# A change to a kernel

A Trainium2 kernel in raw Bass. Each change is traced through the code before it is run; then its result is given, and at the end why.

## The inputs

From the reference program:

~~~python
kernel_name = 'mk_xattn_ffn_d4_seqx_r4_e49ff5'
~~~

The reference program's inputs, by name, type and shape:

~~~text
x: float32 [8, 256, 256]
ctx_2048: float32 [8, 256, 512]
mask_BxS2_if0: int32 [8, 256]
mask_BxS2_fk1: float32 [8, 256]
L0_xattn_W_in: float32 [256, 256]
L0_xattn_b_in: float32 [256]
L0_xattn_g_res: float32 [256]
L0_xattn_g_init: float32 [512]
L0_ffn_g_info: float32 [12, 2, 256]
L0_ffn_W_qkv: float32 [256, 768]
L0_ffn_W_proj: float32 [256, 256]
L0_ffn_b_proj: float32 [256]
L1_xattn_w_qkv: float32 [768, 256]
L1_xattn_w_proj: float32 [256, 256]
L1_xattn_b_proj: float32 [256]
L1_ffn_router_w: float32 [8, 256]
L1_ffn_w1: float32 [256, 3072]
L1_ffn_w2: float32 [3072, 256]
L2_xattn_Wq: float32 [256, 1024]
L2_xattn_Wkv: float32 [512, 2048]
L2_xattn_null_kv: float32 [2, 64]
L2_xattn_Wout: float32 [1024, 256]
L2_xattn_ln_scale: float32 [256]
L2_xattn_ln_bias: float32 [256]
L2_ffn_k0: bool [512, 1024]
L2_ffn_k1: bool [1024, 1024]
L2_ffn_k2: bool [1024, 256]
L2_ffn_s0: float32 []
L2_ffn_s1: float32 []
L2_ffn_s2: float32 []
L3_xattn_W_src: float32 [512, 512]
L3_xattn_b_src: float32 [512]
L3_xattn_W_tgt: float32 [256, 256]
L3_xattn_b_tgt: float32 [256]
L3_xattn_W_out: float32 [256, 512]
L3_xattn_b_out: float32 [256]
L3_ffn_in_proj_w: float32 [768, 256]
L3_ffn_in_proj_b: float32 [768]
L3_ffn_out_proj_w: float32 [256, 256]
L3_ffn_out_proj_b: float32 [256]
L3_ffn_ln1_g: float32 [256]
L3_ffn_ln1_b: float32 [256]
L3_ffn_ln2_g: float32 [256]
L3_ffn_ln2_b: float32 [256]
L3_ffn_wg: float32 [256, 8]
L3_ffn_w1: float32 [8, 256, 1024]
L3_ffn_b1: float32 [8, 1024]
L3_ffn_w2: float32 [8, 1024, 256]
L3_ffn_b2: float32 [8, 256]
~~~

## The kernel

This version passes the check below. Parts that the changes do not touch are left out, as marked.

~~~python
from contextlib import ExitStack
import math
import numpy as np
import concourse.bass as bass
from concourse import mybir
STAGES = 8
F32 = mybir.dt.float32
BF16 = mybir.dt.bfloat16
I32 = mybir.dt.int32
U32 = mybir.dt.uint32
U8 = mybir.dt.uint8
ALU = mybir.AluOpType
ACT = mybir.ActivationFunctionType
AX = mybir.AxisListType
ds = bass.ds
B, N, D = 8, 256, 256
T = B * N
P = 128
KD = D // P
GT = 512
NG = T // GT
# ... lines 22 to 28 left out
def shape_constants():
# ... lines 30 to 32 left out
    parts["ident"] = (p == f)
# ... lines 34 to 47 left out
    parts["iota8"] = np.broadcast_to(np.arange(8)[None, :], (P, 8))
# ... lines 49 to 54 left out
CONST_AT, _ = shape_constants()
CONST_COLS = sum(n for _, n in CONST_AT.values())
class Program:
    pass
def feature_rows(w):
    return w.rearrange("(k p) m -> p k m", p=P)
def build(nc, A, out):
    top = ExitStack()
    with top:
        g = Program()
        g.nc, g.A = nc, A
        def sb(name, shape, dt=F32, ctx=top):
            return ctx.enter_context(nc.sbuf_tensor(name, shape, dt))
        g.used = []
        def sem(name):
            s = nc.alloc_semaphore(name=name)
            g.used.append(s)
            return s
# ... lines 73 to 76 left out
        g.sb, g.sem = sb, sem
        g.bank = [top.enter_context(nc.psum_tensor(f"bank{i}", [P, 512], F32)) for i in range(8)]
        g.X = sb("X", [P, KD, T])
        g.XN = sb("XN", [P, KD, T])
# ... lines 81 to 84 left out
        g.ln_cent = sb("ln_cent", [P, 2, KD, GT])
        g.ln_sq = sb("ln_sq", [P, 2, KD, GT])
        g.ln_std = sb("ln_std", [P, 2, 4])
        g.ln_rstd = sb("ln_rstd", [P, 2, 4])
        g.ln_rm = sb("ln_rm", [P, 2, 3, 4])
        g.hold = sb("hold", [P, 1])
        g.pool_hold = sb("pool_hold", [P, 1])
        g.onesb = sb("onesb", [P, P], BF16)
        start_phase(g)
        if STAGES >= 1:
            depool_layer(g)
            end_layer()
        if STAGES >= 2:
            register_attention_layer(g)
            end_layer()
        if STAGES >= 3:
# ... lines 101 to 107 stand in the diff
            null_attention_layer(g)
            end_layer()
        if STAGES >= 6:
            layer_norm_phase(g, "n2f")
            sign_ffn_layer(g)
            end_layer()
        if STAGES >= 7:
            masked_attention_layer(g)
            end_layer()
        if STAGES >= 8:
            position_attention_layer(g)
            end_layer()
        store_phase(g, out)
def hold_pool(g, po):
    return po.tensor_tensor(g.pool_hold[:], g.eps5[:], g.eps6[:], ALU.add)
def start_phase(g):
    nc = g.nc
    loaded = g.sem("start_loaded")
    g.made = made = nc.alloc_semaphore(name="start_made")
    with nc.Block() as block:
        @block.sync
        def _(sp):
            sp.dma_start(g.cst[:], g.A["const"]).then_inc(loaded, 16)
            sp.dma_start(g.X[:], feature_rows(g.A["x"])).then_inc(loaded, 16)
            sp.wait_ge(loaded, 32)
        @block.vector
        def _(v):
            v.memset(g.eps5[:], EPS).then_inc(made, 1)
            v.memset(g.eps6[:], 1e-6).then_inc(made, 1)
            v.memset(g.onesb[:], 1.0).then_inc(made, 1)
def store_phase(g, out):
    nc = g.nc
    stored = g.sem("stored")
    with nc.Block() as block:
        @block.sync
        def _(sp):
            sp.dma_start(feature_rows(out), g.X[:]).then_inc(stored, 16)
            sp.wait_ge(stored, 16)
def layer_norm_phase(g, tag, src=None, dst=None, gain=None, shift=None, resid=None, rms_gain=None, eps=None,
                     prefetch=None, prepare=None, by_position=False):
    nc = g.nc
    src = g.X if src is None else src
    dst = g.XN if dst is None else dst
    eps = g.eps5 if eps is None else eps
    ident, mean = g.c("ident"), g.c("mean")
    names = ["mean_ready", "centred", "squared", "var_ready", "std_ready", "rstd_ready", "spread", "normed"]
    S = Program()
    (S.mean_ready, S.centred, S.squared, S.var_ready, S.std_ready, S.rstd_ready, S.spread, S.normed) = (
        g.sem(f"{tag}_{n}") for n in names)
    rm = g.sem(f"{tag}_rms_step")
    rmstd = g.sem(f"{tag}_rms_std")
    written = g.sem(f"{tag}_written")
    with nc.Block() as block:
        if prefetch is not None:
            @block.sync
            def _(sp):
                prefetch(sp)
        if prepare is not None:
            @block.gpsimd
            def _(po):
                prepare(po)
        @block.tensor
        def _(pe):
            with pe.Fori(0, NG // 2) as pair:
                gi = 2 * pair
                for j in range(2):
                    for k in range(KD):
                        mm = pe.matmul(g.bank[j][:], mean, src[:, k, ds((gi + j) * GT, GT)],
                                       start=(k == 0), stop=(k == KD - 1))
                    mm.then_inc(S.mean_ready, 1)
                for j in range(2):
                    pe.wait_ge(S.squared, gi + j + 1)
# ... lines 180 to 184 left out
                for j in range(2):
# ... lines 186 to 189 left out
                    mm.then_inc(S.spread, 1)
        @block.scalar
        def _(act):
            with act.Fori(0, NG // 2) as pair:
                gi = 2 * pair
                for j in range(2):
                    act.wait_ge(S.centred, gi + j + 1)
                    act.activation(g.ln_sq[:, j], g.ln_cent[:, j], ACT.Square).then_inc(S.squared, 1)
# ... lines 198 to 206 left out
        def _(v):
            with v.Fori(0, NG // 2) as pair:
# ... lines 209 to 214 left out
                for j in range(2):
                    v.wait_ge(S.std_ready, gi + j + 1)
                    if rms_gain is None:
                        v.reciprocal(g.ln_rstd[:, j], g.ln_std[:, j]).then_inc(S.rstd_ready, 1)
                    else:
                        v.reciprocal(g.ln_std[:, j], g.ln_std[:, j]).then_inc(rm, 1)
# ... lines 221 to 226 left out
                        v.reciprocal(g.ln_rm[:, j, 1], g.ln_rm[:, j, 1]).then_inc(S.normed, 1)
# ... lines 228 to 231 left out
                for j in range(2):
                    v.wait_ge(S.spread, gi + j + 1)
                    for k in range(KD):
# ... lines 235 to 246 left out
                        else:
                            done = v.scalar_tensor_tensor(g.ln_sq[:, j, k], g.ln_cent[:, j, k], gain[:, k:k + 1],
                                                          g.bank[4 + j][:], ALU.mult, ALU.mult)
                            done.then_inc(S.normed, 1)
# ... lines 251 to 258 left out
def depool_layer(g):
    nc, A = g.nc, g.A
    ident, iota, chan = g.c("ident"), g.c("iota"), g.c("chan")
    with ExitStack() as ctx:
        sb = lambda n, s, dt=F32: g.sb("dp_" + n, s, dt, ctx)
# ... lines 264 to 278 left out
        loaded, s1, tr, ct, cp = (g.sem("dp_" + n) for n in ("loaded", "step", "turned", "hits", "plugs"))
        with nc.Block() as block:
            @block.sync
            def _(sp):
                sp.dma_start(lens[:], A["mask_BxS2_if0"]).then_inc(loaded, 16)
                sp.dma_start(W[:], feature_rows(A["L0_xattn_W_in"])).then_inc(loaded, 16)
                sp.dma_start(bias[:], A["L0_xattn_b_in_col"]).then_inc(loaded, 16)
                sp.dma_start(gres[:], A["L0_xattn_g_res_col"]).then_inc(loaded, 16)
                sp.dma_start(ginit[:], A["L0_xattn_g_init"][0:D].unsqueeze(0).to_broadcast([P, D])).then_inc(loaded, 16)
                sp.wait_ge(loaded, 80)
            @block.tensor
            def _(pe):
                pe.wait_ge(s1, 6)
                for c in range(2):
                    mm = pe.transpose(g.bank[0][:, c * B:(c + 1) * B], ends[:, c * P:(c + 1) * P], ident[0:B, 0:B])
                mm.then_inc(tr, 1)
                with pe.Fori(0, B) as b:
                    pe.wait_ge(ct, 2 * b + 2)
                    for c in range(2):
                        mm = pe.matmul(g.bank[1][:, 0:N], g.onesb[:], hit[:, c], start=(c == 0), stop=(c == 1))
                    mm.then_inc(tr, 1)
            @block.vector
            def _(v):
# ... lines 302 to 305 left out
                v.tensor_tensor_scan(ends[:], lensf[:], zeros[0:B], 0.0, ALU.add, ALU.add).then_inc(s1, 1)
                v.wait_ge(s1, 3)
                v.tensor_scalar(ends[:], ends[:], -1.0, None, ALU.add).then_inc(s1, 1)
# ... lines 309 to 311 left out
                v.tensor_tensor(ends[:], ends[:], wrap[:], ALU.add).then_inc(s1, 1)
# ... lines 313 to 315 left out
                with v.Fori(0, B) as b:
                    v.tensor_copy(col[:].unsqueeze(2), endsT[:, :, ds(b, 1)]).then_inc(cp, 1)
                    v.wait_ge(cp, 4 * b + 1)
                    for c in range(2):
                        v.tensor_scalar(hit[:, c], iota, col[:, c:c + 1], None, ALU.is_equal).then_inc(ct, 1)
                    v.wait_ge(tr, b + 2)
                    v.tensor_scalar(bnd[:], g.bank[1][:, 0:N], 1.0, None, ALU.min).then_inc(cp, 1)
                    v.wait_ge(cp, 4 * b + 2)
                    v.tensor_tensor_scan(count[:], bnd[:], zeros[:], 0.0, ALU.add, ALU.add).then_inc(cp, 1)
                    v.wait_ge(cp, 4 * b + 3)
                    v.tensor_scalar(plug[:, ds(b * N, N)], count[:], -1.0, 0.0, ALU.add, ALU.max).then_inc(cp, 1)
                    v.wait_ge(cp, 4 * b + 4)
# ... lines 328 to 336 left out
        ld = [g.sem(f"dq_loaded{j}") for j in range(2)]
        aged, dec, sums, std, rec, us, mm2, done = (g.sem("dq_" + n) for n in (
            "aged", "decayed", "sums", "std", "rec", "patches", "out_ready", "group_done"))
        with nc.Block() as block:
            @block.sync
            def _(sp):
                def load(gi, j):
                    sp.dma_start(cx[:, j], A["ctx_tok"][ds(gi * GT, GT), :].rearrange("(t p) d -> p t d", p=P))\
                      .then_inc(ld[j], 16)
                load(0, 0)
                load(1, 1)
                with sp.Fori(0, NG // 2 - 1) as pair:
                    gi = 2 * pair
                    for j in range(2):
                        sp.wait_ge(done, gi + j + 1)
                        load(gi + j + 2, j)
            @block.scalar
            def _(act):
                with act.Fori(0, NG // 2) as pair:
                    g0 = 2 * pair
                    for j in range(2):
# ... lines 358 to 362 left out
                        act.activation(rs[:], ss[:], ACT.Sqrt, scale=1.0 / DC, bias=g.eps5[:]).then_inc(std, 1)
                        act.wait_ge(aged, 4 * gi + 4)
                        act.activation(gd[:], age[:], ACT.Exp, scale=-DT, bias=0.0).then_inc(dec, 1)
                        act.wait_ge(done, gi + 1)
            @block.vector
            def _(v):
                with v.Fori(0, NG // 2) as pair:
                    g0 = 2 * pair
                    for j in range(2):
                        gi = g0 + j
                        pl = plug[:, ds(gi * GT, GT)]
                        for c in range(2):
                            v.tensor_scalar(age[:, c], pl, chan[:, 2 + c:3 + c], 0.0, ALU.add, ALU.max).then_inc(aged, 1)
# ... lines 376 to 378 left out
                        v.reciprocal(rs[:], rs[:]).then_inc(rec, 1)
# ... lines 380 to 390 left out
                        o.then_inc(done, 1)
                        v.wait_ge(done, gi + 1)
            @block.tensor
            def _(pe):
                with pe.Fori(0, NG) as gi:
# ... lines 396 to 406 left out
                    pe.wait_ge(done, gi + 1)
def attention_stream(g, ctx, tag, heads, dh, groups, keys, front, front_at, q_of, k_of, v_of, slot_of, project, finish,
                     wl, n_weights, mask=None, own_keys=False, load=None, n_loads=0, load_after=None, null=None, reg=None):
    nc = g.nc
    ident = g.c("ident")
# ... lines 412 to 424 left out
    sb = lambda n, s, dt=F32: g.sb(f"{tag}_{n}", s, dt, ctx)
# ... lines 426 to 431 left out
    spreadS = sb("spread", [P, 2, 512])
    outT = sb("outT", [P, OC, N])
    (scored, maxed, exped, turned, copied_v, copied_a, ready, freed_v, freed_a, valued, inverted, widened, scaled) = (
        g.sem(f"{tag}_{n}") for n in ("scored", "maxed", "exped", "turned", "copied_by_vector", "copied_by_scalar",
                                      "shared_ready", "freed_by_vector", "freed_by_scalar", "valued", "inverted",
                                      "widened", "scaled"))
    ld = [g.sem(f"{tag}_loaded{j}") for j in range(2)] if n_loads else None
    S = [g.bank[u] for u in range(4)]
# ... lines 440 to 443 left out
    if null is not None:
# ... lines 445 to 448 left out
        null_taken, null_scaled = g.sem(tag + "_null_taken"), g.sem(tag + "_null_scaled")
    if reg is not None:
        RN = 16 * REG
        rq0 = sb("rq0", [P, KD, REG])
        rq = sb("rq", [P, KD, 16, REG])
        rp = sb("rp", [RN, N])
# ... lines 455 to 491 left out
    for n, use in enumerate(order):
# ... lines 493 to 497 left out
    def wait_front(eng, b):
        for who in "va":
            taken = [("front", b, k) for k in range(len(front)) if front[k][0] == who]
# ... lines 501 to 505 left out
    with nc.Block() as block:
        @block.sync
        def _(sp):
            if n_loads:
                for b in range(B):
                    if b >= 2:
                        load_after(sp, b - 2, ready, ready_at, valued, R)
                    for d in load(sp, b):
                        d.then_inc(ld[b % 2], 16)
            sp.wait_ge(wl, 16 * n_weights)
# ... lines 516 to 529 left out
        def _(pe):
# ... lines 531 to 552 left out
            def turn(n, f):
                fill = FILLS * n + f
                last = f if NB == 4 else 2 * f + 1
                pe.wait_ge(exped, 4 * n + last + 1)
                if fill >= 2:
                    pe.wait_ge(copied_v if f % 2 == 0 else copied_a, (fill - 2) // 2 + 1)
                for j in range(4):
                    u, blk = (f, j) if NB == 4 else (2 * f + j // 2, j % 2)
                    c0 = (blk // KC) * keys + (blk % KC) * P
                    mm = pe.transpose(TB[f % 2][:, j * P:(j + 1) * P], prob[:, n % 2, u, c0:c0 + P], ident)
                mm.then_inc(turned, 1)
# ... lines 564 to 586 left out
            def shared(use):
# ... lines 588 to 596 left out
                elif use[0] == "spread":
# ... lines 598 to 600 left out
                    for m in range(2):
                        for i in range(2):
                            mm = pe.matmul(bank[:, m * N + i * P:m * N + (i + 1) * P],
                                           wide[:, f % 2, i, m * hc:(m + 1) * hc].rearrange("p h d -> p (h d)"),
                                           ident, start=True, stop=True)
# ... lines 606 to 741 left out
        def _(v):
            v.wait_ge(wl, 16 * n_weights)
            def maxima(n, u):
                v.wait_ge(scored, 4 * n + u + 1)
                v.tensor_reduce(nmax[:, n % 2, u], S[u][:, 0:W].rearrange("p (h k) -> p h k", h=per),
                                AX.X, ALU.max, negate=True).then_inc(maxed, 1)
            def copy_turned(n, f):
                v.wait_ge(turned, FILLS * n + f + 1)
                o = pT[:, n // 2 % 2, 4 * f:4 * f + 4, n % 2] if GA == 4 else pT[:, n % 2, :, f]
                v.tensor_copy(o, TB[f % 2][:].rearrange("p (j q) -> p j q", j=4)).then_inc(copied_v, 1)
            def invert(f):
                v.wait_ge(exped, 4 * RF * (f + 1))
                v.reciprocal(inv[:, f % 2], sums[:, f % 2]).then_inc(inverted, 1)
# ... lines 755 to 766 left out
            def scale(f):
                b, fb = divmod(f, FB)
                v.wait_ge(valued, RF // VR * (f + 1))
                wait_freed(v, ("spread", f))
                v.tensor_tensor(outT[:, 2 * fb:2 * fb + 2].rearrange("p m q -> p (m q)"), O[:], spreadS[:, f % 2],
                                ALU.mult).then_inc(scaled, 1)
                if reg is not None:
                    wait_freed(v, ("reg", b, 3))
                    v.wait_ge(scaled, 2 * f + 1)
                    v.tensor_tensor(outT[:, :, 0:REG], outT[:, :, 0:REG], rout[:], ALU.add).then_inc(scaled, 1)
            def reg_queries(b):
                wait_front(v, b)
                v.tensor_tensor(rq0[:], reg["q"](0, b), reg["q"](1, b), ALU.add).then_inc(reg_made, 1)
# ... lines 780 to 784 left out
            def shared(use):
                bank = shared_bank(use)
                if use[0] == "reg" and use[2] == 0:
                    v.wait_ge(ready, ready_at[use])
                    v.tensor_reduce(rst[:, 0:1], bank[0:RN, 0:N], AX.X, ALU.max, negate=True).then_inc(reg_maxed, 1)
# ... lines 790 to 806 left out
                if use[0] == "reg" and use[2] == 1:
                    v.wait_ge(freed_a, freed_at[("reg", use[1], 0)])
                    v.reciprocal(rst[:, 2:3], rst[:, 1:2]).then_inc(reg_inverted, 1)
# ... lines 810 to 843 left out
def register_attention_layer(g):
    nc, A = g.nc, g.A
    with ExitStack() as ctx:
        sb = lambda n, s, dt=F32: g.sb("ra_" + n, s, dt, ctx)
# ... lines 848 to 850 left out
        wl, wp = g.sem("rs_weights"), g.sem("ra_weights")
        qm = sb("qm", [P, T], BF16)
        km = sb("km", [P, B, 2, N], BF16)
        with ExitStack() as inner:
            ib = lambda n, s, dt=F32: g.sb("rs_" + n, s, dt, inner)
            info = ib("info", [P, KD])
            def prefetch(sp):
                sp.dma_start(Wqkv[:], feature_rows(A["L0_ffn_W_qkv"])).then_inc(wl, 16)
                sp.dma_start(info[:], A["L0_info_col"]).then_inc(wl, 16)
                sp.dma_start(Wp[:], feature_rows(A["L0_ffn_W_proj"])).then_inc(wp, 16)
                sp.dma_start(bias[:], A["L0_ffn_b_proj_col"]).then_inc(wp, 16)
# ... lines 862 to 875 left out
            ga, gb, qp, qc, q2s, dt, ns, rs, rt, mn, smp, fin, sent = (g.sem("rs_" + n) for n in (
                "info_step", "info_product", "q_product", "q_copied", "q_squared", "dots", "norms", "inverse",
                "ratio", "mean_product", "sim_copied", "class_step", "rows_sent"))
            with nc.Block() as block:
                @block.sync
                def _(sp):
                    sp.wait_ge(fin, 15)
                    for r in [32 * quad + c for quad in range(4) for c in range(2)]:
                        sp.dma_start(qm[r:r + 1, :], rows[:, r % 32].rearrange("p b n -> p (b n)")).then_inc(sent, 16)
                        sp.dma_start(km[r:r + 1], krows[:, r % 32]).then_inc(sent, 16)
                    sp.wait_ge(sent, 16 * 16)
# ... lines 887 to 913 left out
                def _(act):
                    act.wait_ge(gb, 1)
                    act.activation(gn[:, 0:1], g.bank[7][0:16, 0:1], ACT.Sqrt).then_inc(ga, 1)
                    with act.Fori(0, NG) as gi:
                        act.wait_ge(qc, gi + 1)
                        for m in range(KD):
                            a = act.activation(q2[:, m], q[:, m], ACT.Square)
                        a.then_inc(q2s, 1)
                        act.wait_ge(dt, 2 * gi + 2)
                        act.activation(nr[:], g.bank[3][0:16, :], ACT.Sqrt).then_inc(ns, 1)
                        act.wait_ge(smp, gi + 1)
                @block.vector
                def _(v):
# ... lines 927 to 933 left out
                    v.reciprocal(gn[:, 1:2], gn[:, 0:1]).then_inc(ga, 1)
                    v.wait_ge(ga, 6)
                    with v.Fori(0, NG) as gi:
# ... lines 937 to 941 left out
                        v.reciprocal(nr[:], nr[:]).then_inc(rs, 1)
# ... lines 943 to 957 left out
                    v.reciprocal(span[:], span[:]).then_inc(fin, 1)
# ... lines 959 to 966 left out
                    v.tensor_scalar(rows[:, 1], pos[:], -1.0, 1.0, ALU.mult, ALU.add).then_inc(fin, 1)
# ... lines 968 to 979 left out
        made, cleared = g.sem("ra_made"), g.sem("ra_cleared")
        with nc.Block() as block:
            @block.vector
            def _(v):
                v.memset(rmask[:], 1.0).then_inc(made, 1)
                v.wait_ge(made, 1)
                v.memset(rmask[0:1], 0.0).then_inc(made, 1)
            @block.gpsimd
            def _(po):
                po.memset(vz[:], 0.0).then_inc(cleared, 1)
# ... lines 990 to 1016 left out
def add_to_stream(g, bias):
    def finish(v, bank, b):
        for m in range(KD):
            x = g.X[:, m, b * N:(b + 1) * N]
            f = v.scalar_tensor_tensor(x, bank[:, m * N:(m + 1) * N], bias[:, m:m + 1], x, ALU.add, ALU.add)
        return f
    return finish
def qkv_front(g, Wqkv, qz, even, keys_of, values_of, plain_values_of=None):
    def two_chunks(first):
        def product(pe, bank, b):
            for m in range(KD):
                for k in range(KD):
                    mm = pe.matmul(bank[:, m * N:(m + 1) * N], Wqkv[:, k, (first + m) * P:(first + m + 1) * P],
                                   g.XN[:, k, b * N:(b + 1) * N], start=(k == 0), stop=(k == KD - 1))
# ... lines 1031 to 1036 left out
    def take_keys(act, bank, b):
        return act.activation(keys_of(b), bank[:].rearrange("p (m n) -> p m n", m=KD), ACT.Copy)
    def value_product(pe, bank, b):
        for t in range(2):
            for k in range(KD):
                mm = pe.matmul(bank[:, t * D:(t + 1) * D], g.XN[:, k, b * N + t * P:b * N + (t + 1) * P],
# ... lines 1043 to 1055 left out
def context_attention_layer(g):
    nc, A = g.nc, g.A
    with ExitStack() as ctx:
        sb = lambda n, s, dt=F32: g.sb("ca_" + n, s, dt, ctx)
# ... lines 1060 to 1065 left out
        wl, zeroed = g.sem("ca_weights"), g.sem("ca_zeroed")
        def prefetch(sp):
            sp.dma_start(Wqkv[:], feature_rows(A["L1_xattn_w_qkv"])).then_inc(wl, 16)
            sp.dma_start(Wp[:], feature_rows(A["L1_xattn_w_proj"])).then_inc(wl, 16)
            sp.dma_start(bias[:], A["L1_xattn_b_proj_col"]).then_inc(wl, 16)
# ... lines 1071 to 1074 left out
        layer_norm_phase(g, "n1x", prefetch=prefetch, prepare=prepare)
        def load(sp, b):
            yield sp.dma_start(kk[:, b % 2, :, 0:N], feature_rows(A["ctx"][0:D, b * N:(b + 1) * N]))
            yield sp.dma_start(vv[:, b % 2, 0:2],
                               A["ctx_values"][b * N:(b + 1) * N, :].rearrange("(t p) d -> p t d", p=P))
        def load_after(sp, b, ready, ready_at, valued, R):
            sp.wait_ge(valued, R // 2 * (b + 1))
        front = qkv_front(g, Wqkv, qz, g.c("even16"), lambda b: kk[:, b % 2, :, N:2 * N], lambda b: vv[:, b % 2, 2:4])
        def q_of(h, i, b):
            s = 32 * ((h % 8) // 2)
            return qz[s:s + 32, b % 2, h % 2, h // 8, i * P:(i + 1) * P]
        def k_of(h, i, b):
            s = 32 * ((h % 8) // 2)
            return kk[s:s + 32, b % 2, h // 8, :]
        groups = [[[8 * m + 2 * a + odd] for a in range(4)] for m in range(2) for odd in range(2)]
        attention_stream(g, ctx, "ca", 16, 16, groups, 2 * N, front, (0, 4, 6), q_of, k_of,
                         lambda h, c, b: vv[:, b % 2, c, 32 * h:32 * h + 32], pair_slot,
                         project(Wp, KD), add_to_stream(g, bias), wl, 3, load=load, n_loads=2, load_after=load_after)
# ... lines 1093 to 1238 stand in the diff
    INNER = H * DH
    IC = INNER // P
    with ExitStack() as outer:
        gain = g.sb("na_gain", [P, KD], F32, outer)
        shift = g.sb("na_shift", [P, KD], F32, outer)
        with ExitStack() as ctx:
            sb = lambda n, s, dt=F32: g.sb("na_" + n, s, dt, ctx)
            Wq = sb("Wq", [P, KD, INNER])
            Wkv = sb("Wkv", [P, KC, 2 * INNER])
            Wo = sb("Wo", [P, IC, D])
            cxT = sb("cxT", [P, 2, KC, N])
            qq = sb("q", [P, 2, IC, N])
            kk = sb("k", [P, 2, IC, N + 1])
            vv = sb("v", [P, 2, 2, INNER])
            nv = sb("nv", [P, IC, H])
            nk = sb("nk", [P, IC])
            wl, nkl, placed = g.sem("na_weights"), g.sem("na_null_loaded"), g.sem("na_null_placed")
            def prefetch(sp):
                for half in range(2):
                    sp.dma_start(nk[half * DH:(half + 1) * DH, :], A["L2_null_key"]).then_inc(nkl, 16)
                sp.dma_start(Wq[:], feature_rows(A["L2_xattn_Wq"])).then_inc(wl, 16)
                sp.dma_start(Wkv[:], feature_rows(A["L2_xattn_Wkv"])).then_inc(wl, 16)
                sp.dma_start(Wo[:], feature_rows(A["L2_xattn_Wout"])).then_inc(wl, 16)
                sp.dma_start(nv[:].rearrange("p k h -> p (k h)"), A["L2_null_values"]).then_inc(wl, 16)
                sp.dma_start(gain[:], A["L2_xattn_ln_scale_col"]).then_inc(wl, 16)
                sp.dma_start(shift[:], A["L2_xattn_ln_bias_col"]).then_inc(wl, 16)
# ... lines 1265 to 1269 left out
            layer_norm_phase(g, "n2x", prefetch=prefetch, prepare=prepare)
            def load(sp, b):
                yield sp.dma_start(cxT[:, b % 2], feature_rows(A["ctx"][:, b * N:(b + 1) * N]))
            front = []
            for m0 in range(0, IC, 2):
                def q_product(pe, bank, b, m0=m0):
                    for m in range(2):
                        for k in range(KD):
                            mm = pe.matmul(bank[:, m * N:(m + 1) * N], Wq[:, k, (m0 + m) * P:(m0 + m + 1) * P],
                                           g.XN[:, k, b * N:(b + 1) * N], start=(k == 0), stop=(k == KD - 1))
# ... lines 1280 to 1289 left out
                def k_take(eng, bank, b, m0=m0):
                    return eng.activation(kk[:, b % 2, m0:m0 + 2, 0:N], bank[:].rearrange("p (m n) -> p m n", m=2),
                                          ACT.Copy)
# ... lines 1293 to 1306 left out
            def finish(v, bank, b):
                return v.tensor_copy(g.XN[:, :, b * N:(b + 1) * N], bank[:].rearrange("p (m n) -> p m n", m=KD))
# ... lines 1309 to 1325 left out
def sign_ffn_layer(g):
    nc, A = g.nc, g.A
    F1, F2 = 1024, 1024
    C1, C2 = F1 // P, F2 // P
    with ExitStack() as ctx:
        sb = lambda n, s, dt=F32: g.sb("sf_" + n, s, dt, ctx)
        W0 = sb("W0", [P, KD, F1], BF16)
        W1 = sb("W1", [P, C1, F2], BF16)
        W2 = sb("W2", [P, C2, D], BF16)
        sc = sb("sc", [P, 3])
        with ExitStack() as inner:
# ... lines 1337 to 1341 left out
            wl, st = g.sem("sk_loaded"), g.sem("sk_step")
            with nc.Block() as block:
                @block.sync
                def _(sp):
                    sp.dma_start(k0[:], feature_rows(A["L2_ffn_k0"])).then_inc(wl, 16)
                    sp.dma_start(k1[:], feature_rows(A["L2_ffn_k1"])).then_inc(wl, 16)
                    sp.dma_start(k2[:], feature_rows(A["L2_ffn_k2"])).then_inc(wl, 16)
                    for n in range(3):
                        sp.dma_start(sc[:, n:n + 1], A[f"L2_ffn_s{n}"].unsqueeze(0).to_broadcast([P, 1])).then_inc(wl, 16)
                    sp.wait_ge(wl, 96)
                @block.vector
                def _(v):
                    v.wait_ge(wl, 96)
                    b0 = k0[:].bitcast(U8)
                    v.tensor_tensor(dif[:], b0[:, 0:KD], b0[:, KD:2 * KD], ALU.subtract).then_inc(st, 1)
                    v.wait_ge(st, 1)
                    v.tensor_scalar(W0[:], dif[:], 2.0, None, ALU.mult).then_inc(st, 1)
                    v.tensor_scalar(W1[:], k1[:].bitcast(U8), 2.0, -1.0, ALU.mult, ALU.add).then_inc(st, 1)
                    v.tensor_scalar(W2[:], k2[:].bitcast(U8), 2.0, -1.0, ALU.mult, ALU.add).then_inc(st, 1)
                    v.tensor_scalar(sc[:, 0:2], sc[:, 0:2], 2.0, None, ALU.mult).then_inc(st, 1)
# ... lines 1362 to 1366 left out
        xc, st, sp0, hp, ha, s1, hs, y, done = (g.sem("sf_" + n) for n in (
            "group_copied", "x_split", "x_parts", "hidden", "relu", "h_split", "h_parts", "output", "group_done"))
        CT = C1 + C2
        with nc.Block() as block:
            @block.gpsimd
            def _(po):
                with po.Fori(0, NG) as gi:
                    po.tensor_copy(xf[:], g.XN[:, :, ds(gi * GT, GT)]).then_inc(xc, 1)
                    po.wait_ge(done, gi + 1)
            @block.tensor
            def _(pe):
                with pe.Fori(0, NG) as gi:
                    pe.wait_ge(sp0, gi + 1)
                    for c in range(CT):
# ... lines 1381 to 1395 left out
                        mm.then_inc(hp, 1)
# ... lines 1397 to 1403 left out
                    pe.wait_ge(done, gi + 1)
            @block.scalar
            def _(act):
                with act.Fori(0, NG) as gi:
                    for c in range(CT):
                        act.wait_ge(hp, CT * gi + c + 1)
                        if c >= 4:
                            act.wait_ge(hs, CT * gi + c - 3)
                        n = 0 if c < C1 else 1
                        act.activation(hf[:, c % 4], g.bank[c % 4][:], ACT.Relu, scale=sc[:, n:n + 1]).then_inc(ha, 1)
                    act.wait_ge(done, gi + 1)
            @block.vector
            def _(v):
                with v.Fori(0, NG) as gi:
                    v.wait_ge(xc, gi + 1)
# ... lines 1419 to 1427 left out
                    f.then_inc(done, 1)
                    v.wait_ge(done, gi + 1)
def masked_attention_layer(g):
    nc, A = g.nc, g.A
    H, DH = 8, 32
    with ExitStack() as ctx:
        sb = lambda n, s, dt=F32: g.sb("ma_" + n, s, dt, ctx)
# ... lines 1435 to 1449 left out
        wl, ml, st = g.sem("ma_weights"), g.sem("mk_loaded"), g.sem("mk_step")
        def prefetch(sp):
            m1 = A["mask_BxS2_fk1"].rearrange("b n -> (b n)")
            sp.dma_start(mrow[:], m1.unsqueeze(0).to_broadcast([P, T])).then_inc(ml, 16)
            sp.dma_start(mcol[:], A["mask_col"]).then_inc(ml, 16)
            for t, name in ((Ws, "L3_xattn_W_src"), (Wt, "L3_xattn_W_tgt"), (Wo, "L3_xattn_W_out")):
                sp.dma_start(t[:], feature_rows(A[name])).then_inc(wl, 16)
            sp.dma_start(bs[:], A["L3_xattn_b_src_col"]).then_inc(wl, 16)
            sp.dma_start(bt[:], A["L3_xattn_b_tgt_col"]).then_inc(wl, 16)
            sp.dma_start(bo[:], A["L3_xattn_b_out_col"]).then_inc(wl, 16)
            sp.dma_start(bv[:], A["L3_xattn_b_src"][D:2 * D].unsqueeze(0)).then_inc(wl, 16)
        def prepare(po):
            po.wait_ge(ml, 32)
            po.tensor_scalar(drop[:], mrow[:], 0.0, -BIG, ALU.is_equal, ALU.mult).then_inc(st, 1)
# ... lines 1464 to 1497 left out
        def v_take(act, bank, b):
            for t in range(2):
                o = act.activation(vv[:, b % 3, t], bank[:, t * D:(t + 1) * D], ACT.Copy,
                                   scale=mcol[:, 2 * b + t:2 * b + t + 1])
# ... lines 1502 to 1521 left out
def position_attention_layer(g):
    nc, A = g.nc, g.A
    H, DH, NP = 4, 64, 16
    with ExitStack() as outer:
# ... lines 1526 to 1528 left out
        with ExitStack() as ctx:
# ... lines 1530 to 1540 left out
            wl, made = g.sem("pa_weights"), g.sem("pa_made")
            def prefetch(sp):
                sp.dma_start(W[:], feature_rows(A["L3_ffn_in_proj_w"])).then_inc(wl, 16)
                sp.dma_start(Wo[:], feature_rows(A["L3_ffn_out_proj_w"])).then_inc(wl, 16)
                sp.dma_start(bi[:], A["L3_ffn_in_proj_b_col"]).then_inc(wl, 16)
                sp.dma_start(bo[:], A["L3_ffn_out_proj_b_col"]).then_inc(wl, 16)
                sp.dma_start(bv[:], A["L3_ffn_in_proj_b"][2 * D:3 * D].unsqueeze(0)).then_inc(wl, 16)
                sp.dma_start(gain[:], A["L3_ffn_ln1_g_col"]).then_inc(wl, 16)
                sp.dma_start(shift[:], A["L3_ffn_ln1_b_col"]).then_inc(wl, 16)
# ... lines 1550 to 1606 left out
        expert_layer(g, lambda prefetch, prepare: layer_norm_phase(g, "npa", src=Y, dst=g.XN, gain=gain, shift=shift,
                                                                   prefetch=prefetch, prepare=prepare))
def expert_layer(g, norm):
    nc, A = g.nc, g.A
    E, FF = 8, 1024
    CAP = T // E
    FC = FF // P
    TT = T // P
    ident = g.c("ident")
    with ExitStack() as outer:
# ... lines 1617 to 1620 left out
        with ExitStack() as ctx:
# ... lines 1622 to 1667 left out
            def prefetch(sp):
                sp.dma_start(Wg[:], feature_rows(A["L3_ffn_wg"])).then_inc(wl, 16)
                sp.dma_start(gain[:], A["L3_ffn_ln2_g_col"]).then_inc(wl, 16)
                sp.dma_start(shift[:], A["L3_ffn_ln2_b_col"]).then_inc(wl, 16)
                load_weights(sp, 0)
                load_weights(sp, 1)
                sp.wait_ge(zeroed, 1)
                for n in range(T // (4 * P)):
                    sp.dma_start(sent[n * 4 * P:(n + 1) * 4 * P, :].rearrange("(t p) d -> p t d", p=P), zero[:])\
                      .then_inc(zs, 16)
# ... lines 1678 to 1680 left out
                po.tensor_scalar(rev8[:], g.c("iota8"), -1.0, float(E), ALU.mult, ALU.add).then_inc(made, 1)
# ... lines 1682 to 1686 left out
            with nc.Block() as block:
# ... lines 1688 to 1804 left out
                def _(v):
                    spread = lambda t: t[:].unsqueeze(2).to_broadcast([P, TT, E])
# ... lines 1807 to 1917 left out
    A = {k: nc.dram_tensor("in_" + k, v.shape, _mybir.dt.from_np(v.dtype), kind="ExternalInput").ap()
         for k, v in lay.items()}
# ... lines 1920 to 1923 left out
~~~

## The check

Each version is built for the chip and then run in the instruction-level simulator with its race detector on. The run must end, and the outputs must be finite and agree with the reference within bounds. A version can fail by a data race, a semaphore race, a deadlock, NaN or inf, wrong values, a read of memory that it has not written, or a refusal by the build. The simulator fills memory that was never written with NaN and refuses most reads of bytes that still belong to an earlier tile.

## Change 1, to the kernel above

~~~diff
--- before.py
+++ after.py
@@ -101,7 +101,6 @@
             context_attention_layer(g)
             end_layer()
         if STAGES >= 4:
-            layer_norm_phase(g, "n1f")
             routed_ffn_layer(g)
             end_layer()
         if STAGES >= 5:
@@ -1093,146 +1092,204 @@
 def routed_ffn_layer(g):
     nc, A = g.nc, g.A
     E, WIDTHS = 8, [256] * 4 + [512] * 4
+    first_col = [sum(WIDTHS[:e]) for e in range(E)]
     TW = sum(WIDTHS)
     CH = TW // P
-    RS = 28
-    expert = [e for e, w in enumerate(WIDTHS) for _ in range(w // P)]
+    NI = NG * E
     ident = g.c("ident")
+    def chunks(i):
+        gi, e = divmod(i, E)
+        return range(CH * gi + first_col[e] // P, CH * gi + (first_col[e] + WIDTHS[e]) // P)
+    item_of = [i for i in range(NI) for _ in chunks(i)]
     with ExitStack() as ctx:
         sb = lambda n, s, dt=F32: g.sb("rf_" + n, s, dt, ctx)
         W1 = sb("W1", [P, KD, TW])
         W2 = sb("W2", [P, CH, D])
         Wr = sb("Wr", [P, KD, E])
-        xg = sb("xg", [P, KD, GT])
         ex = sb("ex", [P, 4, E])
         pr = sb("pr", [P, 4, E])
         top = sb("top", [P, 4, 8])
         idx = sb("idx", [P, 4, 8], U32)
         idf = sb("idf", [P, 4, 8])
         den = sb("den", [P, 4])
-        comb = sb("comb", [P, 4, E])
-        comb2 = sb("comb2", [P, 4, E])
-        cw = sb("cw", [P, E, GT])
+        won = sb("won", [P, 2, 4, E])
+        comb = sb("comb", [P, 2, 4, E])
         r = sb("r", [P, 3, GT])
-        rc = sb("rc", [P, 3, GT])
-        hh = sb("hh", [P, 3, GT])
-        wl, xc, rp, ee, rv, cp, cc, hp, ra, rcd, hd, y, done = (g.sem("rf_" + n) for n in (
-            "weights", "group_copied", "logits", "exp", "route_step", "spread", "spread_copied", "hidden", "relu",
-            "weighted", "squared", "output", "group_done"))
+        h = sb("h", [P, 8, GT])
+        acc = sb("acc", [P, 2, 4, D])
+        router, chosen = g.sem("rf_router_loaded"), g.sem("rf_route_step")
+        weights = [g.sem(f"rf_weights{e}") for e in range(E)]
+        logits, taken, h_ready, relu, squared, y_ready, mixed, turned, added = (g.sem("rf_" + n) for n in (
+            "logits_ready", "logits_taken", "hidden_ready", "relu", "squared", "output_ready", "mixed", "turned", "added"))
+        def prefetch(sp):
+            sp.dma_start(Wr[:], feature_rows(A["L1_ffn_router_w"])).then_inc(router, 16)
+            for e in range(E):
+                c = slice(first_col[e], first_col[e] + WIDTHS[e])
+                sp.dma_start(W1[:, :, c], feature_rows(A["L1_ffn_w1"])[:, :, c]).then_inc(weights[e], 16)
+                k = slice(first_col[e] // P, (first_col[e] + WIDTHS[e]) // P)
+                sp.dma_start(W2[:, k], feature_rows(A["L1_ffn_w2"])[:, k]).then_inc(weights[e], 16)
+        layer_norm_phase(g, "n1f", prefetch=prefetch)
+        BR = g.bank[3]
+        STEPS = 21
+        def output(i, t):
+            return g.bank[4 + 2 * (i % 2) + t // 2][:, (t % 2) * D:(t % 2 + 1) * D]
         with nc.Block() as block:
             @block.sync
             def _(sp):
-                sp.dma_start(Wr[:], feature_rows(A["L1_ffn_router_w"])).then_inc(wl, 16)
-                sp.dma_start(W1[:], feature_rows(A["L1_ffn_w1"])).then_inc(wl, 16)
-                sp.dma_start(W2[:], feature_rows(A["L1_ffn_w2"])).then_inc(wl, 16)
-                sp.wait_ge(wl, 48)
-            @block.gpsimd
-            def _(po):
-                with po.Fori(0, NG) as gi:
-                    po.tensor_copy(xg[:], g.XN[:, :, ds(gi * GT, GT)]).then_inc(xc, 1)
-                    for c in range(CH):
-                        po.wait_ge(ra, CH * gi + c + 1)
-                        if c == 0:
-                            po.wait_ge(cc, E * gi + E)
-                        if c >= 3:
-                            po.wait_ge(hd, CH * gi + c - 2)
-                        po.tensor_tensor(rc[:, c % 3], r[:, c % 3], cw[:, expert[c]], ALU.mult).then_inc(rcd, 1)
-                        po.wait_ge(rcd, CH * gi + c + 1)
-                    po.wait_ge(done, gi + 1)
+                sp.wait_ge(router, 16)
+                for e in range(E):
+                    sp.wait_ge(weights[e], 32)
             @block.tensor
             def _(pe):
-                pe.wait_ge(wl, 48)
-                with pe.Fori(0, NG) as gi:
-                    pe.wait_ge(xc, gi + 1)
+                def route(gi):
+                    if gi >= 2:
+                        pe.wait_ge(added, KD * (gi - 1))
+                    elif gi == 1:
+                        pe.wait_ge(taken, 1)
                     for t in range(4):
                         for k in range(KD):
-                            mm = pe.matmul(g.bank[0][:, t * E:(t + 1) * E], xg[:, k, t * P:(t + 1) * P], Wr[:, k],
-                                           start=(k == 0), stop=(k == KD - 1))
-                    mm.then_inc(rp, 1)
-                    pe.wait_ge(rv, RS * gi + RS)
-                    for e in range(E):
-                        if e >= 2:
-                            pe.wait_ge(cc, E * gi + e - 1)
-                        for t in range(4):
-                            mm = pe.matmul(g.bank[e % 2][:, t * P:(t + 1) * P],
-                                           comb[:, t, e:e + 1].to_broadcast([P, P]), ident, start=True, stop=True)
-                        mm.then_inc(cp, 1)
-                    def out(c):
-                        pe.wait_ge(hd, CH * gi + c + 1)
-                        for m in range(KD):
-                            mm = pe.matmul(g.bank[6 + m][:], W2[:, c, m * P:(m + 1) * P], hh[:, c % 3],
-                                           start=(c == 0), stop=(c == CH - 1), skip_group_check=True)
-                        mm.then_inc(y, 1)
-                    for c in range(CH):
-                        if c >= 3:
-                            pe.wait_ge(ra, CH * gi + c - 2)
+                            mm = pe.matmul(BR[:, t * E:(t + 1) * E], g.XN[:, k, gi * GT + t * P:gi * GT + (t + 1) * P],
+                                           Wr[:, k], start=(k == 0), stop=(k == KD - 1))
+                    mm.then_inc(logits, 1)
+                def hidden(i):
+                    gi, e = divmod(i, E)
+                    if gi == 0:
+                        pe.wait_ge(weights[e], 32)
+                    for n in chunks(i):
+                        if n >= 3:
+                            pe.wait_ge(relu, n - 2)
+                        c = n % CH
                         for k in range(KD):
-                            mm = pe.matmul(g.bank[2 + c % 3][:], W1[:, k, c * P:(c + 1) * P], xg[:, k],
-                                           start=(k == 0), stop=(k == KD - 1))
-                        mm.then_inc(hp, 1)
-                        if c >= 2:
-                            out(c - 2)
-                    out(CH - 2)
-                    out(CH - 1)
-                    pe.wait_ge(done, gi + 1)
+                            mm = pe.matmul(g.bank[n % 3][:], W1[:, k, c * P:(c + 1) * P],
+                                           g.XN[:, k, gi * GT:(gi + 1) * GT], start=(k == 0), stop=(k == KD - 1))
+                        mm.then_inc(h_ready, 1)
+                def out(i):
+                    own = chunks(i)
+                    pe.wait_ge(squared, own[-1] + 1)
+                    for t in range(4):
+                        if i >= 2:
+                            pe.wait_ge(mixed, 4 * (i - 2) + t // 2 * 2 + 2)
+                        for n in own:
+                            mm = pe.matmul(output(i, t), h[:, n % 8, t * P:(t + 1) * P], W2[:, n % CH],
+                                           start=(n == own[0]), stop=(n == own[-1]), skip_group_check=True)
+                        mm.then_inc(y_ready, 1)
+                def turn(gi, m):
+                    pe.wait_ge(mixed, 4 * E * (gi + 1))
+                    if m == 1:
+                        pe.wait_ge(added, KD * gi + 1)
+                    else:
+                        pe.wait_ge(taken, min(gi + 2, NG))
+                    for t in range(4):
+                        mm = pe.transpose(BR[:, t * P:(t + 1) * P], acc[:, gi % 2, t, m * P:(m + 1) * P], ident)
+                    mm.then_inc(turned, 1)
+                pe.wait_ge(router, 16)
+                route(0)
+                hidden(0)
+                for i in range(NI):
+                    if i + 1 < NI:
+                        hidden(i + 1)
+                    out(i)
+                    gi, e = divmod(i, E)
+                    if e == 3 and gi + 1 < NG:
+                        route(gi + 1)
+                    if gi > 0 and e < KD:
+                        turn(gi - 1, e)
+                for m in range(KD):
+                    turn(NG - 1, m)
             @block.scalar
             def _(act):
-                with act.Fori(0, NG) as gi:
-                    act.wait_ge(rp, gi + 1)
-                    act.activation(ex[:].rearrange("p t e -> p (t e)"), g.bank[0][:, 0:4 * E], ACT.Exp, scale=-1.0)\
-                       .then_inc(ee, 1)
-                    for e in range(E):
-                        act.wait_ge(cp, E * gi + e + 1)
-                        act.activation(cw[:, e], g.bank[e % 2][:], ACT.Copy).then_inc(cc, 1)
-                    for c in range(CH):
-                        act.wait_ge(hp, CH * gi + c + 1)
-                        if c >= 3:
-                            act.wait_ge(hd, CH * gi + c - 2)
-                        act.activation(r[:, c % 3], g.bank[2 + c % 3][:], ACT.Relu).then_inc(ra, 1)
-                    act.wait_ge(done, gi + 1)
+                def take(gi):
+                    act.wait_ge(logits, gi + 1)
+                    if gi > 0:
+                        act.wait_ge(chosen, STEPS * (gi - 1) + 2)
+                    act.activation(ex[:].rearrange("p t e -> p (t e)"), BR[:, 0:4 * E], ACT.Exp, scale=-1.0)\
+                       .then_inc(taken, 1)
+                def rectify(i):
+                    for n in chunks(i):
+                        act.wait_ge(h_ready, n + 1)
+                        if n >= 3:
+                            act.wait_ge(squared, n - 2)
+                        act.activation(r[:, n % 3], g.bank[n % 3][:], ACT.Relu).then_inc(relu, 1)
+                take(0)
+                rectify(0)
+                for i in range(NI):
+                    if i + 1 < NI:
+                        rectify(i + 1)
+                    gi, e = divmod(i, E)
+                    if e == 3 and gi + 1 < NG:
+                        take(gi + 1)
             @block.vector
             def _(v):
-                with v.Fori(0, NG) as gi:
-                    v.wait_ge(ee, gi + 1)
-                    v.tensor_scalar(ex[:], ex[:], 1.0, None, ALU.add).then_inc(rv, 1)
-                    v.wait_ge(rv, RS * gi + 1)
-                    v.reciprocal(pr[:], ex[:]).then_inc(rv, 1)
-                    v.wait_ge(rv, RS * gi + 2)
+                def choose(gi):
+                    base = STEPS * gi
+                    v.wait_ge(taken, gi + 1)
+                    v.tensor_scalar(ex[:], ex[:], 1.0, None, ALU.add).then_inc(chosen, 1)
+                    v.wait_ge(chosen, base + 1)
+                    v.reciprocal(pr[:], ex[:]).then_inc(chosen, 1)
+                    v.wait_ge(chosen, base + 2)
+                    v.memset(g.hold[:], 0.0)
                     for t in range(4):
-                        v.memset(g.hold[:], 0.0)
-                        v.max(top[:, t], pr[:, t]).then_inc(rv, 1)
-                        v.wait_ge(rv, RS * gi + 2 + 2 * t + 1)
-                        v.memset(g.hold[:], 0.0)
-                        v.max_index(idx[:, t], top[:, t], pr[:, t]).then_inc(rv, 1)
-                        v.wait_ge(rv, RS * gi + 2 + 2 * t + 2)
-                    v.tensor_copy(idf[:], idx[:]).then_inc(rv, 1)
-                    v.tensor_tensor(den[:], top[:, :, 0], top[:, :, 1], ALU.add).then_inc(rv, 1)
-                    v.wait_ge(rv, RS * gi + 12)
-                    v.tensor_scalar(den[:], den[:], 1e-20, None, ALU.add).then_inc(rv, 1)
-                    v.wait_ge(rv, RS * gi + 13)
-                    v.reciprocal(den[:], den[:]).then_inc(rv, 1)
-                    v.wait_ge(rv, RS * gi + 14)
+                        v.max(top[:, t], pr[:, t]).then_inc(chosen, 1)
+                    v.wait_ge(chosen, base + 6)
+                    v.memset(g.hold[:], 0.0)
+                    for t in range(4):
+                        v.max_index(idx[:, t], top[:, t], pr[:, t]).then_inc(chosen, 1)
+                    v.tensor_tensor(den[:], top[:, :, 0], top[:, :, 1], ALU.add).then_inc(chosen, 1)
+                    v.wait_ge(chosen, base + 10)
+                    v.tensor_copy(idf[:], idx[:]).then_inc(chosen, 1)
+                    v.wait_ge(chosen, base + 11)
+                    v.tensor_scalar(den[:], den[:], 1e-20, None, ALU.add).then_inc(chosen, 1)
+                    v.wait_ge(chosen, base + 12)
                     for n in range(2):
-                        v.tensor_tensor(top[:, :, n], top[:, :, n], den[:], ALU.mult).then_inc(rv, 1)
-                    v.wait_ge(rv, RS * gi + 16)
+                        v.tensor_tensor(won[:, n], g.c("iota8").unsqueeze(1).to_broadcast([P, 4, E]),
+                                        idf[:, :, n:n + 1].to_broadcast([P, 4, E]), ALU.is_equal).then_inc(chosen, 1)
+                    v.wait_ge(chosen, base + 13)
+                    v.reciprocal(den[:], den[:]).then_inc(chosen, 1)
+                    v.wait_ge(chosen, base + 16)
+                    for n in range(2):
+                        v.tensor_tensor(top[:, :, n], top[:, :, n], den[:], ALU.mult).then_inc(chosen, 1)
+                    for n in range(2):
+                        v.wait_ge(chosen, base + 17 + n)
+                        v.tensor_tensor(won[:, n], won[:, n], top[:, :, n:n + 1].to_broadcast([P, 4, E]), ALU.mult)\
+                         .then_inc(chosen, 1)
+                    v.wait_ge(chosen, base + 20)
+                    v.tensor_tensor(comb[:, gi % 2], won[:, 0], won[:, 1], ALU.add).then_inc(chosen, 1)
+                def square(i):
+                    for n in chunks(i):
+                        v.wait_ge(relu, n + 1)
+                        if n >= 8:
+                            v.wait_ge(y_ready, 4 * item_of[n - 8] + 4)
+                        v.tensor_tensor(h[:, n % 8], r[:, n % 3], r[:, n % 3], ALU.mult).then_inc(squared, 1)
+                def mix(i):
+                    gi, e = divmod(i, E)
+                    if e == 0:
+                        v.wait_ge(chosen, STEPS * (gi + 1))
                     for t in range(4):
-                        v.tensor_scalar(comb[:, t], g.c("iota8"), idf[:, t, 0:1], top[:, t, 0:1],
-                                        ALU.is_equal, ALU.mult).then_inc(rv, 1)
-                        v.tensor_scalar(comb2[:, t], g.c("iota8"), idf[:, t, 1:2], top[:, t, 1:2],
-                                        ALU.is_equal, ALU.mult).then_inc(rv, 1)
-                        v.wait_ge(rv, RS * gi + 16 + 3 * t + 2)
-                        v.tensor_tensor(comb[:, t], comb[:, t], comb2[:, t], ALU.add).then_inc(rv, 1)
-                    for c in range(CH):
-                        v.wait_ge(rcd, CH * gi + c + 1)
-                        if c >= 3:
-                            v.wait_ge(y, CH * gi + c - 2)
-                        v.tensor_tensor(hh[:, c % 3], rc[:, c % 3], r[:, c % 3], ALU.mult).then_inc(hd, 1)
-                    v.wait_ge(y, CH * gi + CH)
-                    for m in range(KD):
-                        x = g.X[:, m, ds(gi * GT, GT)]
-                        f = v.tensor_tensor(x, g.bank[6 + m][:], x, ALU.add)
-                    f.then_inc(done, 1)
-                    v.wait_ge(done, gi + 1)
+                        v.wait_ge(y_ready, 4 * i + t + 1)
+                        o, c = acc[:, gi % 2, t], comb[:, gi % 2, t, e:e + 1]
+                        if e == 0:
+                            v.tensor_scalar(o, output(i, t), c, None, ALU.mult).then_inc(mixed, 1)
+                        else:
+                            v.wait_ge(mixed, 4 * (i - 1) + t + 1)
+                            v.scalar_tensor_tensor(o, output(i, t), c, o, ALU.mult, ALU.add).then_inc(mixed, 1)
+                def add(gi, m):
+                    v.wait_ge(turned, KD * gi + m + 1)
+                    x = g.X[:, m, gi * GT:(gi + 1) * GT]
+                    v.tensor_tensor(x, BR[:], x, ALU.add).then_inc(added, 1)
+                square(0)
+                choose(0)
+                for i in range(NI):
+                    if i + 1 < NI:
+                        square(i + 1)
+                    mix(i)
+                    gi, e = divmod(i, E)
+                    if e == 5 and gi + 1 < NG:
+                        choose(gi + 1)
+                    if gi > 0 and e < KD:
+                        add(gi - 1, e)
+                for m in range(KD):
+                    add(NG - 1, m)
+                v.wait_ge(added, KD * NG)
 def null_attention_layer(g):
     nc, A = g.nc, g.A
     H, DH = 16, 64
~~~

### Trace

1. Hunks in order.
 - The separate `layer_norm_phase(g, "n1f")` call goes from `build`; it reappears inside `routed_ffn_layer` with a `prefetch`.
 - Constants: `first_col`, `NI = NG * E` = 32, `chunks`, `item_of`; `RS` = 28 becomes `STEPS = 21`.
 - Buffers: `xg`, `comb2`, `cw`, `rc`, `hh` leave; `won`, a doubled `comb`, `h` (8 slots) and `acc` (2 x 4 x D) arrive.
 - Semaphores: `router`, `weights[e]`, `chosen`, and nine others.
 - PE: hidden in banks 0-2, `BR` = bank 3 (logits and transposes), outputs in banks 4-7.
 - Scalar: `take`, `rectify`. Vector: `choose`, `square`, `mix`, `add`. The Pool block goes.

2. Sizes. `WIDTHS` sums to 3072, so `CH` = 24. Items 0-3 own chunks 0-7 in pairs; items 4-7 own 8-11, 12-15, 16-19 and 20-23. `W1`, `W2` keep their sizes. The removed working tiles shrink from about 38 KiB (`xg` 4, `cw` 16, three of 6) to 30 KiB (`r` 6, `h` 16, `acc` 8), so space does not grow meaningfully.

3. Are weights loaded before use? Each `weights[e]` receives two DMAs of 16, and `hidden` waits for 32, the full total, at gi = 0. The router waits for 16. `W2` for item e is covered by the same wait, made in `hidden(e)` before `out(e)`. XN is complete after the norm block, as before the change. Closed by `pe.wait_ge(weights[e], 32)`.

4. Counts in `choose`: ex+1 gives 1, reciprocal 2, four `max` 3-6, four `max_index` 7-10, den 11, idf 12, den plus 1e-20 13, won 14-15, den reciprocal 16, top 17-18, won product 19-20, comb 21. This equals `STEPS`. Reads: `max_index` follows base+6; idf follows base+10; the den add follows 11; `won` follows 12; the reciprocal follows 13; the top products follow 16; the won products follow 17+n; comb follows 20. Every producer is covered. Both broadcasts have shape [P, 4, 8] in SBUF, legal on Vector. The `hold` memset stands between each new wait and its first max-type instruction.

5. Chunk pipeline. PE chunk n waits `relu` n-2, so chunk n-3 has left bank n%3. Scalar waits `squared` n-2 before reusing `r[n%3]`. Vector waits y_ready of `item_of[n-8]`: n = 8 needs item 0, n = 12 (item 5) needs item 2, n = 24 (item 8) needs item 6, value 28. Is there a cycle? `square(8)` runs before `mix(7)` and needs `out(6)`; PE issues `out(6)` before `hidden(8)`, and `out(6)` needs mixed only up to 4*4+4 = 20, from item 4. No cycle there. At the last item, 31, `out(31)` needs mixed 120 from item 29, available before `mix(31)`.

6. Bank 3. `route(1)` after `out(3)` waits taken 1. `turn(0,0)` at i = 8 waits mixed 32 and taken 2; `take(1)` was issued at i = 3. `turn(0,1)` at i = 9 waits added 1, issued after `mix(8)`. `route(2)` at i = 11 waits added 2. `turn(3,0)` waits mixed 128 and taken 4. Does that cover `add(2,1)`'s read of `BR`? That add is issued at i = 25, before `mix(26)`, and the Vector queue is FIFO, so mixed 128 comes later. Further, `mix(26)` onward follows `add(2,1)` by many waited instructions. No deadlock and no obvious overlap here.

7. `acc[gi%2]`: group gi+2 writes it at e == 0, after Vector has waited on both `turned` counts of group gi. `comb[gi%2]` is rewritten by `choose(gi+2)` after the mixes of group gi, which the chained `mixed` waits cover. The arithmetic agrees: weight times (relu squared times W2), summed over experts, equals the old weighting before W2. `turn` restores [feature, token] layout for `g.X[:, m]`.

8. Output banks. `output(i, t)` is `bank[4 + 2 * (i % 2) + t // 2]`, columns `(t % 2) * D` on. Item 0: t = 0 uses bank 4 columns 0-255, t = 1 bank 4 columns 256-511, t = 2 and 3 share bank 5. Accumulation: t = 1's `start` clears the written bits of bank 4, but t = 0's group has already ended, so its sum is unharmed.

9. Does rewriting a bank wait for its readers? For item 2, t = 0, PE waits mixed 4*0 + 0 + 2 = 2, both halves of bank 4 read. For t = 2 it waits 4. The write after read across items is held at bank grain.

10. Does reading a bank wait for its other writer? PE issues for item 0: t = 0's two matmuls, `mm.then_inc(y_ready, 1)` giving 1, then t = 1's two matmuls into bank 4, giving 2. For i < 2 no wait lies between them; for later items t = 1's wait is the value t = 0 already met. Vector in `mix(0)` does `v.wait_ge(y_ready, 4 * i + t + 1)` = 1, then `v.tensor_scalar(o, output(i, t), c, ...)` reads bank 4, columns 0-255. At value 1 PE is free to be writing bank 4, columns 256-511, on all 128 partitions. Nothing makes PE wait for this read, nor Vector wait for 2.

11. Could an earlier wait cover it? `mix(0)` also waits chosen 21 and follows `square(1)`, which waits relu 4; both concern events PE reaches before or beside `out(0)`, none after t = 1. In a middle item, i = 12: Vector waits y_ready 49, PE then writes t = 1 in the same bank 4 with four matmuls of 256 columns. t = 2 and 3 in bank 5 repeat it, and item 31 does so in banks 6 and 7. Columns are disjoint, but the Trainium skill's PSUM page says a TensorE write and a VectorE read of one bank and quadrant collide even at disjoint columns, and asks for a guard by bank. The exposure recurs twice in each of 32 items.

12. Weighing. Slots, counts, the lock order and the arithmetic hold. The one fault is the per-`t` `y_ready` wait against a bank shared by two `t`. It is unordered from the first item and the overlap is likely in time once Vector keeps pace with PE. The forecast is a PSUM bank conflict between `mix` and `out`.

Verdict before the run: it fails with a data race (chance of passing: 23 in 100).

### Result

The version failed with a data race.

~~~text
PsumBankConflict: PSUM bank conflict (core 0): DVE READ(bank4) and the earlier PE WRITE(bank4) both use PSUM bank 4, partitions 0-31, and nothing orders them: the earlier instruction is PE instruction #3684 and engine DVE is only synchronized with PE instructions through #3682.
Prior Instruction I-9263 :  PE Matmult out=[dt.float32@bank4_set+256:[[512, 128], [1, 256]]] in=[dt.float32@rf_W2_set+256:[[6144, 128], [1, 256]], dt.float32@rf_h_set+640:[[4096, 128], [1, 128]]] start_tensor_calc=False stop_tensor_calc=True tile_size=(128, 128) tile_position=(0, 0)  update:S[rf_output_ready]++1
Current Instruction I-10497 : DVE TensorScalarPtr wait:S[rf_output_ready]>=1 out=[dt.float32@rf_acc_set:[[2048, 128], [1, 256]]] in=[dt.float32@bank4_set:[[512, 128], [1, 256]], dt.float32@rf_comb_set:[[64, 128], [1, 1]]] op0=AluOpType.mult reverse0=False op1=AluOpType.bypass reverse1=False apply_transpose=False is_tensor_scalar_addr=False is_scalar_tensor_tensor=False is_tensor_tensor_scan=False negate_second_output=False  update:S[rf_mixed]++1
~~~

## Trying a fix

Step 10 found this: instruction #3684 is item 0's last t = 1 matmul, at `bank4_set+256`, while `S[rf_output_ready]>=1` holds DVE only through #3682, the last for t = 0. `mix` must wait for both writers of each bank: count 2 or 4 within the item.

~~~diff
--- before.py
+++ after.py
@@ -1266,5 +1266,5 @@
                         v.wait_ge(chosen, STEPS * (gi + 1))
                     for t in range(4):
-                        v.wait_ge(y_ready, 4 * i + t + 1)
+                        v.wait_ge(y_ready, 4 * i + t // 2 * 2 + 2)
                         o, c = acc[:, gi % 2, t], comb[:, gi % 2, t, e:e + 1]
                         if e == 0:
~~~

The wait now names the last matmul into the bank being read, for banks 4 to 7 and all 32 items. The next write there already waits for both reads of item i-2. No circle forms: `out(i)` needs only `mixed` counts of item i-2, issued before `mix(i)`. Counts and space are unchanged. What remains is a second fault hidden behind the first, most likely at bank 3; its recounted waits appear to hold. Chance of passing: 88 in 100.

The patched version passed the check.

The pass confirms that the `mix` wait was the fault the check met; the patched version was not run on a chip. The patch cures it. It gives up reading the first half while the second is written, the overlap at fault itself. The forecast's "needs only `mixed` counts" is false: `out(i)` also has `pe.wait_ge(squared, own[-1] + 1)`, though `square(i)` is issued before `mix(i)`, so no circle forms.

## Why change 1 failed

The deciding rule is the Trainium skill's PSUM page: a TensorE write and a VectorE read of one bank and quadrant collide even at disjoint columns, raising status 1004 and mostly giving wrong reads. On a chip this would happen whenever the two overlap in time (not run). In the kernel before the change each output had a whole bank, `g.bank[6 + m]`, read after `v.wait_ge(y, CH * gi + CH)`.

The trace in hindsight. Step 10 decided it, and step 11 supplied the bank rule and ruled out earlier waits. The recounts hold: 21 steps in `choose`, `mixed` 20 for `out(6)` and 120 for `out(31)`, `y_ready` 49 for item 12. The message names item 0 only; the later repeats listed in step 11 follow from the same lines. The patched version keeps the space, lock order, bank 3 handling and `acc` reuse of steps 2 to 7, so its pass agrees with those closures as far as the check goes. Step 3's claim that XN is complete rests partly on left-out lines of `layer_norm_phase`.

To carry over. When a change packs two matmul outputs into one PSUM bank and quadrant, check that each read there is ordered against every matmul write to that bank and quadrant, by a wait of the reader or of the writer, and not only against the write of the columns it reads.
